# A change to a kernel

A Trainium2 kernel in raw Bass. Each change is traced through the code before it is run; then its result is given, and at the end why.

## The inputs

From the reference program:

~~~python
kernel_name = 'mk_prb_d4_jaxref_r8_529f4b'
~~~

The reference program's inputs, by name, type and shape:

~~~text
L0_attn_x: float32 [2, 1024, 128]
L0_attn_Wq: float32 [8, 128, 128]
L0_attn_bq: float32 [8, 128]
L0_attn_Wk: float32 [8, 128, 128]
L0_attn_bk: float32 [8, 128]
L0_attn_Wv: float32 [8, 128, 128]
L0_attn_bv: float32 [8, 128]
L0_attn_Wo: float32 [8, 128, 128]
L0_attn_bo: float32 [8, 128]
L0_attn_ln1_s: float32 [8, 128]
L0_attn_ln1_b: float32 [8, 128]
L0_attn_Wf1: float32 [8, 128, 512]
L0_attn_bf1: float32 [8, 512]
L0_attn_Wf2: float32 [8, 512, 128]
L0_attn_bf2: float32 [8, 128]
L0_attn_ln2_s: float32 [8, 128]
L0_attn_ln2_b: float32 [8, 128]
L0_ffn_in_proj_w: float32 [384, 128]
L0_ffn_in_proj_b: float32 [384]
L0_ffn_out_proj_w: float32 [128, 128]
L0_ffn_out_proj_b: float32 [128]
L0_ffn_ln1_g: float32 [128]
L0_ffn_ln1_b: float32 [128]
L0_ffn_ln2_g: float32 [128]
L0_ffn_ln2_b: float32 [128]
L0_ffn_w_group: float32 [128, 4]
L0_ffn_b_group: float32 [4]
L0_ffn_w_expert: float32 [4, 128, 2]
L0_ffn_b_expert: float32 [4, 2]
L0_ffn_w1: float32 [8, 128, 256]
L0_ffn_b1: float32 [8, 256]
L0_ffn_w2: float32 [8, 256, 128]
L0_ffn_b2: float32 [8, 128]
L1_attn_Wq: float32 [128, 128]
L1_attn_Wk: float32 [128, 128]
L1_attn_Wv: float32 [128, 128]
L1_attn_Wf: float32 [128, 256]
L1_attn_g_norm_w: float32 [32]
L1_attn_Wo: float32 [128, 128]
L1_ffn_gate_w: float32 [8, 128]
L1_ffn_W1: float32 [8, 128, 128]
L1_ffn_b1: float32 [8, 128]
L1_ffn_W2: float32 [8, 128, 128]
L1_ffn_b2: float32 [8, 128]
L2_attn_W_in: float32 [128, 512]
L2_attn_conv_w: float32 [256, 1, 4]
L2_attn_conv_b: float32 [256]
L2_attn_W_x: float32 [256, 33]
L2_attn_W_dt: float32 [1, 256]
L2_attn_b_dt: float32 [256]
L2_attn_A_log: float32 [256, 16]
L2_attn_D_param: float32 [256]
L2_attn_W_out: float32 [256, 128]
L2_ffn_gate_w: float32 [14, 128]
L2_ffn_w1: float32 [14, 128, 256]
L2_ffn_b1: float32 [14, 256]
L2_ffn_w2: float32 [14, 256, 128]
L2_ffn_b2: float32 [14, 128]
L3_attn_Wq: float32 [128, 128]
L3_attn_bq: float32 [128]
L3_attn_Wk: float32 [128, 128]
L3_attn_bk: float32 [128]
L3_attn_Wv: float32 [128, 128]
L3_attn_bv: float32 [128]
L3_attn_Wo: float32 [128, 128]
L3_attn_bo: float32 [128]
L3_ffn_w_gate: float32 [352, 128]
L3_ffn_w_up: float32 [352, 128]
L3_ffn_w_down: float32 [128, 352]
~~~

## The kernel

This version passes the check below. Parts that the changes do not touch are left out, as marked.

~~~python
from contextlib import ExitStack, contextmanager
import concourse.bass as bass
from concourse import mybir
F32 = mybir.dt.float32
BF16 = mybir.dt.bfloat16
ALU = mybir.AluOpType
ACT = mybir.ActivationFunctionType
AX = mybir.AxisListType
P = 128
D = 128
HALVES = 2
T = 1024
N = HALVES * T
BANK = 512
BOTH = range(HALVES)
# ... lines 16 to 23 left out
        first = self.base + len(self.lead)
# ... lines 25 to 32 left out
class Core:
    def __init__(self, nc, ctx):
        self.nc, self.ctx, self.taken = nc, ctx, []
# ... lines 36 to 39 left out
        self.at = [0, 0, 0, 0]
        self.quad = [ctx.enter_context(nc.psum_tensor(f"quad{h}", [P, 2 * T], F32)) for h in BOTH]
        self.slot = [[self.quad[h][:, k * T:(k + 1) * T] for k in range(2)] for h in BOTH]
# ... lines 43 to 47 left out
        self.ident = self.sb("ident", [P, P])
# ... lines 49 to 52 left out
    def sb(self, name, shape, dt=F32, ctx=None):
        return (ctx or self.ctx).enter_context(self.nc.sbuf_tensor(name, shape, dt))
    def sem(self, name):
        self.taken.append(self.nc.alloc_semaphore(name))
        return self.taken[-1]
# ... lines 58 to 66 left out
        self.at = [s.end for s in steps]
# ... lines 68 to 76 left out
def norms_pe(core, pe, items, S, ready=None):
    nc, (spe, sact, sdve, _) = core.nc, S
# ... lines 79 to 86 left out
    nc, (spe, sact, sdve, _) = core.nc, S
# ... lines 88 to 92 left out
        nc.scalar.activation(core.sq[h], core.slot[h][s[1]], ACT.Ln, bias=core.eps[eps][:, :]).then_inc(core.act_done[h], 1)
    for h, src, s, i, pre in items:
        act.wait_ge(core.act_done[h], sact.value(pre + "log", i))
        nc.scalar.activation(core.sq[h], core.sq[h], ACT.Exp, scale=-0.5).then_inc(core.act_done[h], 1)
def norm_pe(core, pe, streams, src, s, S, ready=None):
# ... lines 98 to 100 left out
def norm_dve(core, dve, h, out, s, S, i=0, pre=""):
    nc, (spe, sact, sdve, _) = core.nc, S
    dve.wait_ge(core.act_done[h], sact.value(pre + "rstd", i))
    nc.vector.tensor_tensor(out, core.slot[h][s[0]], core.sq[h], ALU.mult).then_inc(core.dve_done[h], 1)
def start(core, x_in):
    nc = core.nc
    S = spe, sact, sdve, spool = core.begin("centre var", "square log rstd", "scaled",
# ... lines 108 to 111 left out
        def _(sp):
            sp.dma_start(core.x[:, :], x_in).then_inc(x_landed, 16)
# ... lines 114 to 129 left out
        def _(pe):
            pe.wait_ge(x_landed, 16)
            pe.wait_ge(core.pool_done[1], spool.value("centre_w"))
            norm_pe(core, pe, BOTH, lambda h: half(core.x, h), (0, 1), S)
        @block.scalar
        def _(act):
            norm_act(core, act, BOTH, 1e-5, (0, 1), S)
        @block.vector
        def _(dve):
            for h in BOTH:
                norm_dve(core, dve, h, half(core.xn, h), (0, 1), S)
def residual_norm(core):
    nc = core.nc
    S = spe, sact, sdve, spool = core.begin("centre var", "square log rstd", "scaled", "")
    with nc.Block() as block:
        @block.tensor
        def _(pe):
            norm_pe(core, pe, BOTH, lambda h: half(core.x, h), (0, 1), S)
        @block.scalar
        def _(act):
            norm_act(core, act, BOTH, 1e-5, (0, 1), S)
        @block.vector
        def _(dve):
            for h in BOTH:
                norm_dve(core, dve, h, half(core.xn, h), (0, 1), S)
# ... lines 155 to 160 left out
        self.slot = [[core.slot[s // 2][s % 2][:, k * TS:(k + 1) * TS] for k in range(2)] for s in EVERY]
# ... lines 162 to 165 left out
def linear_blocks(core, w_att, w_f1, w_f2, cols):
# ... lines 167 to 174 left out
    S = spe, sact, sdve, spool = [Steps(0, text, B) for text in (
# ... lines 176 to 180 left out
        core.sem(n) for n in ("att_landed", "f1_landed", "f2_landed", "cols_landed", "cols_ready"))
    with ExitStack() as ctx:
        sb = lambda name, shape, dt=F32: core.sb(name, shape, dt, ctx)
# ... lines 184 to 192 left out
        sums = per_stream("sums", 2)
        totals = per_stream("totals", 2)
        def segments(engine, segment, enter=None, leave=None):
            fixed = lambda i: lambda c: col[:, i, c:c + 1]
            now, ahead = (lambda c: near[:, 0, c:c + 1]), (lambda c: near[:, 1, c:c + 1])
# ... lines 198 to 209 left out
        with nc.Block() as block:
# ... lines 211 to 282 left out
            def _(dve):
# ... lines 284 to 287 left out
                def segment(att, i, ca, net, j, cn):
# ... lines 289 to 295 left out
                    for s in att:
                        dve.wait_ge(done[s], sdve.value("Q", i))
                        dve.wait_ge(st.pe_done[s], spe.value("v", i))
                        nc.vector.scalar_tensor_tensor(out=mk[s][:, :], in0=st.slot[s][0], scalar=ca(BV), in1=k[s][:, :],
                                                       op0=ALU.add, op1=ALU.mult, accum_out=sums[s][:, 1:2]).then_inc(done[s], 1)
                    for s in att:
                        dve.wait_ge(done[s], sdve.value("kv", i))
                    for s in att:
                        nc.vector.tensor_tensor(totals[s][:, :], sums[att[0]][:, :], sums[att[1]][:, :], ALU.add).then_inc(done[s], 1)
                    for s in att:
# ... lines 306 to 308 left out
                        nc.vector.reciprocal(mk[s][:, :], mk[s][:, :]).then_inc(done[s], 1)
# ... lines 310 to 326 left out
                def enter(i):
                    nc.vector.tensor_copy(near[:, :, :], col[:, bass.ds(i, 2), :]).then_inc(cols_ready, 1)
# ... lines 329 to 336 left out
            def _(pool):
                done = st.pool_done
                for s in EVERY:
                    pool.wait_ge(st.dve_done[s], sdve.value("n2affine", B - 1))
                    x = core.x[:, s * TS:(s + 1) * TS]
                    nc.gpsimd.tensor_tensor(x, x, cur[s][:, :], ALU.add).then_inc(done[s], 1)
HEADS, HD = 16, 8
GROUPS, GH = 4, 4
KT = T // P
# ... lines 346 to 358 stand in the diff
        wv = sb("wv", [P, D])
        col = sb("colqk", [P, 2])
        vb = sb("vb", [P, D])
        full = [[sb(f"full{h}{i}", [P, T]) for i in range(2)] for h in BOTH]
# ... lines 363 to 374 stand in the diff
                sp.dma_start(col[:, :], cols).then_inc(att_w, 16)
                sp.dma_start(wv[:, :], w_v).then_inc(att_w, 16)
                sp.dma_start(vb[:, :], v_bias.partition_broadcast(P)).then_inc(att_w, 16)
                for h in BOTH:
                    for i, (dram, parts, n) in enumerate(((q_dram, Q_PARTS, "q"), (k_dram, K_PARTS, "k"))):
                        sp.wait_ge(core.dve_done[h], sdve.value(f"{n}2"))
                        rows = dram[h].rearrange("g j (t d) x -> t (g j) d x", d=HD)
                        for t, p in enumerate(parts):
                            sp.dma_start(rows[t], part[h][i][p][:, :]).then_inc(stacked, 16)
                    sp.wait_ge(core.dve_done[h], sdve.value("v"))
                    for g in range(GROUPS):
                        sp.dma_start(v_dram[h, g], v[h][:, :, g * GH * HD:(g + 1) * GH * HD]).then_inc(stacked, 16)
                sp.wait_ge(stacked, HALVES * (2 * TERMS + GROUPS) * 16)
            @block.tensor
            def _(pe):
                pe.wait_ge(att_w, 64)
# ... lines 391 to 394 left out
                for h in BOTH:
                    x = half(core.xn, h)
                    pe.wait_ge(core.act_done[h], sact.value("q"))
                    for t in range(KT):
# ... lines 399 to 402 left out
            def _(act):
                act.wait_ge(att_w, 64)
                for h in BOTH:
                    for i, n in enumerate("qk"):
                        act.wait_ge(core.pe_done[h], spe.value(n))
                        nc.scalar.activation(full[h][i][:, :], core.slot[h][i][:, :], ACT.Identity,
                                             bias=col[:, i:i + 1]).then_inc(core.act_done[h], 1)
            @block.vector
            def _(dve):
                dve.wait_ge(att_w, 64)
                for h in BOTH:
                    done = core.dve_done[h]
                    for i, n in enumerate("qk"):
# ... lines 416 to 420 left out
                            nc.vector.tensor_tensor(f[:, :], f[:, :], p[m][:, :], ALU.subtract).then_inc(done, 1)
                            dve.wait_ge(done, sdve.value(f"{n}r{m}"))
                            nc.vector.tensor_copy(p[m + 1][:, :], f[:, :]).then_inc(done, 1)
                    dve.wait_ge(core.pe_done[h], spe.value("v"))
# ... lines 425 to 623 stand in the diff
    out_w, cols_landed = core.sem("out_w"), core.sem("out_cols")
    with ExitStack() as ctx:
        sb = lambda name, shape, dt=F32: core.sb(name, shape, dt, ctx)
        w = sb("wout", [P, GROUPS, D])
        col = sb("colout", [P, 3])
        res = [sb(f"res{h}", [P, T]) for h in BOTH]
        with nc.Block() as block:
            @block.sync
            def _(sp):
                sp.dma_start(col[:, :], cols).then_inc(cols_landed, 16)
                sp.wait_ge(core.pool_done[1], spool.value("w_zero"))
                for j in range(GH):
                    sp.dma_start(w[32 * j:32 * j + HD, :, :], w_out[j]).then_inc(out_w, 16)
            @block.gpsimd
            def _(pool):
                for h in BOTH:
                    if h:
                        pool.wait_ge(core.pool_done[0], spool.value("w_zero"))
                    nc.gpsimd.memset(w[:, :, :], 0.0).then_inc(core.pool_done[h], 1)
            @block.tensor
            def _(pe):
                pe.wait_ge(out_w, GH * 16)
                for h in BOTH:
                    product(nc, core.slot[h][0], [(w[:, g, :], mixed[h][:, g, :]) for g in range(GROUPS)]).then_inc(core.pe_done[h], 1)
                norm_pe(core, pe, BOTH, lambda h: res[h][:, :], (0, 1), S,
                        ready=lambda h: pe.wait_ge(core.dve_done[h], sdve.value("res")))
            @block.scalar
            def _(act):
                norm_act(core, act, BOTH, 1e-5, (0, 1), S)
# ... lines 653 to 663 left out
TILES = N // P
def chained(eng, chained_steps, base=0):
    count = [base]
    def link(ins):
        count[0] += 1
        ins.then_inc(chained_steps, 1)
        eng.wait_ge(chained_steps, count[0])
# ... lines 671 to 684 left out
        self.load, self.store, self.gpsimd, self.logits, self.rest, self.scalar, self.vector, self.logits_copied = (
            programs[n] for n in ("load", "store", "gpsimd", "logits", "rest", "scalar", "vector", "logits_copied"))
def route(core, ctx, name, src, w_router, b_router, kind, E, comb_dram, cap=None):
    nc = core.nc
    EP = 8 if E <= 8 else 16
    R = w_router.shape[1]
    BLOCKS = TILES * EP // P
    w_landed, b_landed, set_up, logits_ready = (core.sem(f"{name}_{n}") for n in ("w_landed", "b_landed", "set_up", "logits_ready"))
    steps, shifted, exps_ready = (core.sem(f"{name}_{n}") for n in ("steps", "shifted", "exps_ready"))
    counted, counts_ready, comb_ready, turned, turned_copied, stored = (
        core.sem(f"{name}_{n}") for n in ("counted", "counts_ready", "comb_ready", "turned", "turned_copied", "stored"))
    sb = lambda n, shape, dt=F32: core.sb(f"{name}_{n}", shape, dt, ctx)
# ... lines 697 to 703 left out
    top, least, total, scale = (sb(n, [P, TILES]) for n in ("top", "least", "total", "scale"))
    pairs = [sb(f"pairs{i}", [P, TILES, 4]) for i in range(4)]
    load = sb("load", [P, EP])
# ... lines 707 to 712 left out
    def store(sp):
        sp.wait_ge(turned_copied, 1)
        rows = comb_dram.rearrange("e (b t p) -> b t e p", b=BLOCKS, p=P)
# ... lines 716 to 741 left out
    def vector(dve):
# ... lines 743 to 750 left out
        if kind == "groups":
            G = R - E
            group, expert = logits[:, :, 0:G], logits[:, :, G:R]
            first, second = (expert.rearrange("p t (g e) -> p t g e", e=2)[:, :, :, e] for e in range(2))
# ... lines 755 to 805 left out
    return Route(load=load_router, store=store, gpsimd=gpsimd, logits=find_logits, rest=rest, scalar=scalar, vector=vector,
                 logits_copied=steps)
def experts(core, name, src, w1, w2, b2, comb_dram, func, router):
# ... lines 809 to 813 left out
    hidden_ready, hidden_read, weighted, summed = (core.sem(f"{name}_{n}") for n in ("hidden_ready", "hidden_read", "weighted", "summed"))
    with ExitStack() as ctx:
        sb = lambda n, shape, dt=F32: core.sb(f"{name}_{n}", shape, dt, ctx)
# ... lines 817 to 822 left out
        ring = core.slot[0]
# ... lines 824 to 846 left out
            def _(pool):
                routing.gpsimd(pool)
# ... lines 849 to 914 left out
def layer_0_output(core, cols, x1):
    nc = core.nc
    S = spe, sact, sdve, spool = core.begin("centre var", "square log rstd", "res scaled affine join", "")
# ... lines 918 to 923 left out
            def _(sp):
                sp.dma_start(col[:, :], cols).then_inc(landed, 16)
            @block.tensor
            def _(pe):
                pe.wait_ge(core.dve_done[0], sdve.value("res"))
                pe.wait_ge(core.dve_done[1], sdve.value("res"))
                norm_pe(core, pe, BOTH, lambda h: res[h][:, :], (0, 1), S)
            @block.scalar
            def _(act):
                norm_act(core, act, BOTH, 1e-5, (0, 1), S)
# ... lines 934 to 946 left out
CHUNK = 64
CH = T // CHUNK
# ... lines 949 to 951 left out
    sb = lambda n, shape: core.sb(n, shape, F32, ctx)
# ... lines 953 to 955 left out
        "after": sb("m_after", [P, P]),
        "first": sb("m_first", [P, P]),
        "ends": sb("m_ends", [P, 2]),
        "heads": sb("m_heads", [P, P]),
# ... lines 960 to 963 left out
        def _(sp):
            for to, w in loads:
                sp.dma_start(to, w).then_inc(landed, 16)
            sp.wait_ge(landed, 16 * len(loads))
# ... lines 968 to 985 left out
def slot_attention_half(core, half_no, wt, wq, m, out):
    nc = core.nc
    GT = KT
    name = f"g{half_no}"
    sem = lambda n: core.sem(f"{name}_{n}")
    raw_ready, raw_copied = sem("raw_ready"), sem("raw_copied")
    with ExitStack() as ctx:
        sb = lambda n, shape, dt=F32: core.sb(f"{name}_{n}", shape, dt, ctx)
        raw = sb("raw", [P, GT, 512])
# ... lines 995 to 1000 left out
        qt = sb("qt", [P, T])
        kt = sb("kt", [P, GH4, T])
# ... lines 1003 to 1013 left out
            def _(pool):
                nc.gpsimd.memset(kt[:, :, :], 0.0).then_inc(cleared, 1)
                nc.gpsimd.memset(Skt[:, :, :], 0.0).then_inc(cleared, 1)
# ... lines 1017 to 1037 left out
                        last = nc.tensor.matmul(core.quad[i][:, t * 512 + HM:(t + 1) * 512], m["after"][:, :], f[:, tile, :],
                                                start=True, stop=True, skip_group_check=True)
# ... lines 1040 to 1276 left out
            def _(sp):
                sp.dma_start(wo[:, :], a["A1_wo"]).then_inc(landed, 16)
                for h in range(GH4):
                    sp.dma_start(gain[32 * h:32 * h + 32, :], a["A1_gain"]).then_inc(landed, 16)
            @block.tensor
            def _(pe):
                for h in BOTH:
                    pe.wait_ge(core.act_done[h], sact.value("square"))
                    product(nc, core.slot[h][0], [(m["heads"][:, :], core.sq[h])]).then_inc(core.pe_done[h], 1)
                pe.wait_ge(landed, 16 * (1 + GH4))
                for h in BOTH:
                    pe.wait_ge(core.dve_done[h], sdve.value("scaled"))
                    product(nc, core.slot[h][1], [(wo[:, :], core.cen[h])]).then_inc(core.pe_done[h], 1)
            @block.scalar
            def _(act):
                for h in BOTH:
                    nc.scalar.activation(core.sq[h], o[h][:, :], ACT.Square).then_inc(core.act_done[h], 1)
                for h in BOTH:
                    act.wait_ge(core.pe_done[h], spe.value("mean"))
                    nc.scalar.activation(core.sq[h], core.slot[h][0], ACT.Ln, bias=core.eps[1e-5][:, :]).then_inc(core.act_done[h], 1)
                    act.wait_ge(core.act_done[h], sact.value("log"))
                    nc.scalar.activation(core.sq[h], core.sq[h], ACT.Exp, scale=-0.5).then_inc(core.act_done[h], 1)
# ... lines 1299 to 1314 left out
    sem = lambda n: core.sem(f"ss_{n}")
    xd_dram = scratch("xd_dram", (HALVES, XR, T))
    with ExitStack() as ctx:
        sb = lambda n, shape, ctx=ctx: core.sb(f"ss_{n}", shape, F32, ctx)
        w_in, w_x, w_dt, w_out = sb("w_in", [P, 4 * P]), sb("w_x", [P, DD, XR]), sb("w_dt", [P, DD * P]), sb("w_out", [P, DD, D])
        cols = sb("cols", [P, DD, CONV + 3])
# ... lines 1321 to 1448 left out
        RING = 4
# ... lines 1450 to 1452 left out
        turns = [(h, s, d) for h in BOTH for s in range(NS) for d in range(DD)]
# ... lines 1454 to 1459 left out
                def _(sp):
                    for n in range(HALVES * NS):
                        h, s = n // NS, n % NS
                        if n >= 2:
                            sp.wait_ge(dbx_ready, DD * (n - 1))
                        sp.dma_start(bs[n % 2][:, :], xd_dram[h, NS + s].partition_broadcast(P)).then_inc(b_landed[n % 2], 16)
                @block.scalar
                def _(act):
                    for n, (h, s, d) in enumerate(turns):
                        if n >= RING:
                            act.wait_ge(scanned, n - RING + 1)
                        nc.scalar.activation(da[n % RING][:, :], dt[h][d][:, :], ACT.Exp, scale=neg_a[:, d, s:s + 1]).then_inc(da_ready, 1)
                @block.gpsimd
                def _(pool):
                    for n, (h, s, d) in enumerate(turns):
                        pool.wait_ge(b_landed[n // DD % 2], 16 * (n // DD // 2 + 1))
                        if n >= RING:
                            pool.wait_ge(summed, n - RING + 1)
                        nc.gpsimd.tensor_tensor(st[n % RING][:, :], u[h][d][:, :], bs[n // DD % 2][:, :], ALU.mult).then_inc(dbx_ready, 1)
# ... lines 1479 to 1535 left out
    scale = float(D) ** -0.5
    start = core.at[0]
    _, sact, sdve, _ = core.begin("", "q k v | exp turned mixed |", "| max neg recip norm | join", "", QT)
    spe = Steps(start, "q k v scores | next turned mixed | last_turned last_mixed out", QT - 1)
    core.at[0] = spe.end
# ... lines 1541 to 1545 left out
        sb = lambda n, shape: core.sb(f"ca_{n}", shape, F32, ctx)
        w, col = sb("w", [P, 4 * D]), sb("col", [P, 4])
        hide = sb("hide", [P, P])
        q, k, p, pt, mixed = ([sb(f"{n}{h}", [P, T]) for h in BOTH] for n in ("q", "k", "p", "pt", "mixed"))
# ... lines 1550 to 1554 left out
            def _(sp):
                sp.dma_start(w[:, :], w_qkvo).then_inc(landed, 16)
                sp.dma_start(col[:, :], cols).then_inc(landed, 16)
            @block.gpsimd
            def _(pool):
                link = chained(pool, built)
                link(nc.gpsimd.memset(hide[:, :], 0.0))
                link(nc.gpsimd.affine_select(out=hide[:, :], in_=hide[:, :], compare_op=ALU.is_ge, fill=-1e30,
                                             base=0, pattern=[[-1, P]], channel_multiplier=1))
# ... lines 1564 to 1659 left out
FCH = [(c, min(P, FI - c)) for c in range(0, FI, P)]
FP4_SCALE_STEPS = 4
def fp4_scales(core, link, jobs):
    nc = core.nc
    for v, r, sign, stat in jobs:
        scale, inv = stat[:, 0, :], stat[:, 1, :]
# ... lines 1666 to 1673 left out
def fp4_values(core, link, job, spare, signed=lambda: None):
# ... lines 1675 to 1678 left out
        link(core.nc.vector.scalar_tensor_tensor(out=u, in0=r, scalar=mid, in1=u, op0=ALU.is_gt, op1=ALU.add))
    link(core.nc.vector.tensor_scalar(w, r, 5.0, 2.0, ALU.is_gt, ALU.mult))
    for mid in (2.5, 3.5):
        link(core.nc.vector.scalar_tensor_tensor(out=w, in0=r, scalar=mid, in1=w, op0=ALU.is_gt, op1=ALU.add))
    link(core.nc.vector.scalar_tensor_tensor(out=u, in0=u, scalar=0.5, in1=w, op0=ALU.mult, op1=ALU.add))
# ... lines 1684 to 1689 left out
def fp4_net(core, w_gate, w_up, w_down, attention_beside):
    nc = core.nc
    name = "fp"
    sem = lambda n: core.sem(f"fp_{n}")
    WN = 2 * len(FCH) * P + FI
    HN = FT * FI // 2
    with ExitStack() as ctx:
        sb = lambda n, shape, ctx=ctx: core.sb(f"fp_{n}", shape, F32, ctx)
        IN = N + WN
# ... lines 1699 to 1707 left out
        landed, zeroed, turned, copied = sem("landed"), sem("zeroed"), sem("turned"), sem("copied")
        with ExitStack() as inner:
            raw = bufs[0][:, N:IN]
# ... lines 1711 to 1716 left out
            with nc.Block() as block:
                @block.gpsimd
                def _(pool):
                    for i in range(2):
                        at = (i * len(FCH) + 2) * P
# ... lines 1722 to 1728 left out
                def _(sp):
                    for i, w in enumerate((w_gate, w_up)):
                        for n, (c, size) in enumerate(FCH):
                            at = (i * len(FCH) + n) * P
                            sp.dma_start(raw[0:size, at:at + P], w[c:c + size, :]).then_inc(landed, 16)
                    sp.dma_start(raw[:, 2 * len(FCH) * P:], w_down).then_inc(landed, 16)
                    sp.wait_ge(landed, 16 * (2 * len(FCH) + 1))
                @block.tensor
                def _(pe):
                    for h in BOTH:
                        for t in range(FT):
                            last = nc.tensor.transpose(core.slot[h][0][:, t * P:(t + 1) * P], half(core.xn, h)[:, t * P:(t + 1) * P], core.ident[:, :])
                        last.then_inc(turned, 1)
# ... lines 1742 to 1755 left out
                def _(dve):
                    link = chained(dve, scaled)
                    for j, third in enumerate(thirds):
                        dve.wait_ge(abs_done, j + 1)
                        fp4_scales(core, link, [third])
# ... lines 1761 to 1775 left out
            with nc.Block() as block:
                @block.tensor
                def _(pe):
                    for i in range(2):
                        for n, (c, size) in enumerate(FCH):
                            at = (i * len(FCH) + n) * P
                            last = nc.tensor.transpose(core.slot[0][0][:, i * BANK + c:i * BANK + c + size], raw[0:size, at:at + P], core.ident[0:size, 0:size])
                    last.then_inc(w_turned, 1)
                    for n, (c, size) in enumerate(FCH):
                        at = 2 * len(FCH) * P + c
# ... lines 1786 to 1792 left out
                    for u in range(HALVES * FT // 2):
                        if u >= 2:
                            pe.wait_ge(h_done, u - 1)
                        for t in range(2):
                            at = (2 * u + t) * P
# ... lines 1798 to 1814 left out
                def _(act):
                    act.wait_ge(w_turned, 1)
                    for i in range(2):
                        nc.scalar.activation(gu_t[i][:, :], core.slot[0][0][:, i * BANK:i * BANK + FI], ACT.Identity).then_inc(w_copied, 1)
                    act.wait_ge(w_turned, 2)
                    for n, (c, size) in enumerate(FCH):
                        nc.scalar.activation(down_t[0:size, n, :], core.slot[0][1][0:size, n * P:(n + 1) * P], ACT.Identity).then_inc(w_copied, 1)
                    for h in BOTH:
                        act.wait_ge(w_turned, 3 + h)
                        nc.scalar.activation(half(xq, h), core.slot[1][h], ACT.Identity).then_inc(w_copied, 1)
                    for u in range(HALVES * FT // 2):
# ... lines 1826 to 1834 left out
                    for i, (h, n) in enumerate(units):
                        size = FCH[n][1]
                        act.wait_ge(h_turned, i + 1)
                        nc.scalar.activation(turned_h[h][0:size, n, :], core.slot[0][i % 2][0:size, :], ACT.Identity).then_inc(h_copied, 1)
                @block.gpsimd
                def _(pool):
                    for j, values in enumerate(hids):
                        pool.wait_ge(rounded, JOB_STEPS * j + 2)
                        pool.wait_ge(signs_done, j + 1)
                        fp4_signs(core, values).then_inc(signed, 1)
                @block.vector
                def _(dve):
                    link = chained(dve, rounded)
                    for u in range(HALVES * FT // 2):
                        h, t = divmod(2 * u, FT)
# ... lines 1850 to 1864 left out
def routed_branch_of_layer_0(core, a, scratch):
    q_dram = scratch("q_dram", (HALVES, GROUPS, GH, ROWS, T), BF16)
    k_dram = scratch("k_dram", (HALVES, GROUPS, GH, ROWS, T), BF16)
    v_dram = scratch("v_dram", (HALVES, GROUPS, P, KT, GH * HD))
# ... lines 1869 to 1878 stand in the diff
                (a["F0_router"], a["F0_router_b"], "groups", 8, comb))
        layer_0_output(core, a["F0_ln2"], x1)
def add_experts(core, name, clip=None):
    nc = core.nc
# ... lines 1883 to 1907 left out
        core = Core(nc, ctx)
# ... lines 1909 to 1928 left out
        def _(sp):
            sp.dma_start(out, core.x[:, :]).then_inc(stored, 16)
            sp.wait_ge(stored, 16)
# ... lines 1932 to 1935 left out
def kernel(**inputs):
# ... lines 1937 to 1989 left out
    scratch = lambda name, shape, dt=F32: nc.dram_tensor(name, shape, dt, kind="Internal").ap()
# ... lines 1991 to 1993 left out
~~~

## The check

Each version is built for the chip and then run in the instruction-level simulator with its race detector on. The run must end, and the outputs must be finite and agree with the reference within bounds. A version can fail by a data race, a semaphore race, a deadlock, NaN or inf, wrong values, a read of memory that it has not written, or a refusal by the build. The simulator fills memory that was never written with NaN and refuses most reads of bytes that still belong to an earlier tile.

## Change 1, to the kernel above

~~~diff
--- before.py
+++ after.py
@@ -346,13 +346,11 @@
 TERMS = 6
 Q_PARTS, K_PARTS = (0, 0, 1, 0, 2, 1), (0, 1, 0, 2, 0, 1)
 ROWS = TERMS * HD
-def attention_stacks(core, ctx):
-    return [[core.sb(f"{n}s{h}", [P, GH, T], BF16, ctx) for h in BOTH] for n in "qk"]
-def attention_inputs(core, w_qk, w_v, cols, v_bias, q_dram, k_dram, v_dram, stacks):
+def attention_inputs(core, w_qk, w_v, cols, v_bias, q_dram, k_dram, v_dram):
     nc = core.nc
     S = spe, sact, sdve, spool = core.begin(
         "q k v", "q k", "q0 qr0 q1 qr1 q2 k0 kr0 k1 kr1 k2 v", "")
-    att_w, stacked, rows_cleared = core.sem("att_w"), core.sem("stacked"), core.sem("rows_cleared")
+    att_w, stacked = core.sem("att_w"), core.sem("stacked")
     with ExitStack() as ctx:
         sb = lambda name, shape, dt=F32: core.sb(name, shape, dt, ctx)
         wqk = sb("wqk", [P, 2 * D])
@@ -363,12 +361,6 @@
         part = [[[sb(f"part{h}{i}{n}", [P, T], BF16) for n in range(3)] for i in range(2)] for h in BOTH]
         v = [sb(f"v{h}", [P, KT, D]) for h in BOTH]
         with nc.Block() as block:
-            @block.gpsimd
-            def _(pool):
-                for h in BOTH:
-                    for stack in stacks:
-                        nc.gpsimd.memset(stack[h][:, :, :], 0.0).then_inc(rows_cleared, 1)
-                pool.wait_ge(rows_cleared, 2 * HALVES)
             @block.sync
             def _(sp):
                 sp.dma_start(wqk[:, :], w_qk).then_inc(att_w, 16)
@@ -425,199 +417,220 @@
                     nc.vector.tensor_tensor(v[h][:, :, :], core.slot[h][0].rearrange("p (t d) -> p t d", d=D),
                                             vb[:, :].rearrange("p (a d) -> p a d", a=1).to_broadcast([P, KT, D]),
                                             ALU.add).then_inc(done, 1)
-def attention(core, q_dram, k_dram, v_dram, qs, ks, mixed):
+LN_EXP = "natural_log_exp_and_others"
+SETS = [(h, g) for h in BOTH for g in range(GROUPS)]
+CHUNKS = 2 * len(SETS)
+UNITS = 16
+PAIRS = UNITS // 2
+ALL = CHUNKS * UNITS
+BUFS = 3
+def attention(core, q_dram, k_dram, v_dram, mixed):
     nc = core.nc
     scale = float(HD) ** -0.5
-    UNITS = GH * KT
-    SEARCHING = 6 * GH + 2
-    MAXES = 2 * UNITS
-    RING = MAXES + 4
+    LEAD = 26
+    TURN_AT, COPY_AT = UNITS + 2, UNITS + 3
+    OUT_AT, SUMS_AT, LOG_AT = UNITS + 3, UNITS + 5, UNITS + 6
     sem = core.sem
-    ones_set, ones_landed, stack_landed, v_landed = sem("ones_set"), sem("ones_landed"), [sem(f"stack_landed{h}") for h in BOTH], [sem(f"v_landed{h}") for h in BOTH]
-    scores_ready, weights_ready, weights_used = sem("scores_ready"), sem("weights_ready"), sem("weights_used")
-    bank_ready, bank_free, maxima_found, maxima_landed = sem("bank_ready"), sem("bank_free"), sem("maxima_found"), sem("maxima_landed")
-    sums_copied, sums_inverted, heads_done = sem("sums_copied"), sem("sums_inverted"), sem("heads_done")
-    READY, COPIED = 2, 1
+    vg_set, ones_set, ones_landed, sets_landed = sem("vg_set"), sem("ones_set"), sem("ones_landed"), [sem(f"set_landed{i}") for i in range(BUFS)]
+    searched, search_read, scored, weighed = sem("searched"), sem("search_read"), sem("scored"), sem("weighed")
+    negated, turned, turned_copied, maxima_landed = sem("negated"), sem("turned"), sem("turned_copied"), [sem(f"maxima_landed{i}") for i in range(2)]
+    weights_used, out_copied, sums_ready, logs_done, inv_done, heads_done = (
+        sem(n) for n in ("weights_used", "out_copied", "sums_ready", "logs_done", "inv_done", "heads_done"))
+    LOADS = 5
+    turns = []
+    for k in range(LEAD):
+        turns.append(("search", k))
+    for r in range(ALL):
+        turns.append(("weigh", r))
+        if r + LEAD < ALL:
+            turns.append(("search", r + LEAD))
+    place = {turn: u for u, turn in enumerate(turns)}
     with ExitStack() as ctx:
         sb = lambda name, shape, dt=F32: core.sb(name, shape, dt, ctx)
-        zeros = sb("zeros", [GH, T], BF16)
-        vg = [sb(f"vg{h}", [P, KT, GH, 32]) for h in BOTH]
-        ones = sb("ones", [GH, T], BF16)
+        qs = [sb(f"qs{i}", [P, 2, T], BF16) for i in range(BUFS)]
+        ks = [sb(f"ks{i}", [P, 2, T], BF16) for i in range(BUFS)]
+        vg = [sb(f"vg{i}", [P, KT, GH, 32]) for i in range(BUFS)]
+        ones = sb("ones", [2, T], BF16)
         spread = sb("spread", [P, P])
-        weights = sb("weights", [P, 2, GH, T])
+        weights = [sb(f"weights{i}", [P, 2, 2, BANK]) for i in range(BUFS)]
         best = sb("best", [P, UNITS, 2])
         neg = sb("neg", [P, UNITS])
-        negb = [sb(f"negb{i}", [UNITS // 2, P], BF16) for i in range(2)]
-        raw = sb("raw", [P, T])
-        inv = sb("inv", [P, T])
-        score = [core.quad[0][:, i * T:(i + 1) * T] for i in range(2)]
-        out = core.quad[1][:, 0:T]
-        bank = [core.quad[1][:, T + i * BANK:T + (i + 1) * BANK] for i in range(2)]
-        def use(n, k):
-            return k + 2 if isinstance(n, int) and n < 0 else n * RING + (RING + k)
+        negb = [sb(f"negb{i}", [UNITS, P], BF16) for i in range(2)]
+        raw = [sb(f"raw{i}", [P, BANK]) for i in range(2)]
+        inv = [sb(f"inv{i}", [P, BANK]) for i in range(2)]
+        ring = [core.quad[0][:, 0:T], core.quad[0][:, T:2 * T], core.quad[1][:, 0:T]]
+        out = [core.quad[1][:, T + i * BANK:T + (i + 1) * BANK] for i in range(2)]
+        pair_of = lambda turn: ring[place[turn] % BUFS]
+        def released(eng, turn):
+            before = place[turn] - BUFS
+            if before >= 0:
+                kind, i = turns[before]
+                eng.wait_ge(search_read if kind == "search" else weighed, i + 1)
         with nc.Block() as block:
             @block.sync
             def _(sp):
-                sp.wait_ge(ones_set, 7)
-                for h in BOTH:
-                    sp.dma_start(ks[h][ROWS:ROWS + 1, :, :], ones[:, :]).then_inc(ones_landed, 16)
-                def load(h, g):
-                    sp.dma_start(qs[h][ROWS:ROWS + 1, :, :], zeros[:, :]).then_inc(stack_landed[h], 16)
-                    sp.dma_start(qs[h][0:ROWS, :, :], q_dram[h, g].rearrange("j r t -> r j t")).then_inc(stack_landed[h], 16)
-                    sp.dma_start(ks[h][0:ROWS, :, :], k_dram[h, g].rearrange("j r t -> r j t")).then_inc(stack_landed[h], 16)
-                    sp.dma_start(vg[h][:, :, :, 0:HD].rearrange("p t j d -> p (t j) d"),
-                                 v_dram[h, g].rearrange("p t (j d) -> p (t j) d", d=HD)).then_inc(v_landed[h], 16)
-                def maxima_rows(n, h):
-                    for i in range(2):
-                        sp.wait_ge(bank_free, use(n - 1, MAXES + i + 1))
-                        for j in range(2):
-                            sp.dma_start(qs[h][ROWS:ROWS + 1, 2 * i + j, :], negb[i][j * KT:(j + 1) * KT, :]).then_inc(maxima_landed, 16)
-                load(0, 0)
-                load(1, 0)
-                maxima_rows(0, 0)
-                def turn(n, h, g, more):
-                    if h == 0 or more:
-                        maxima_rows(n + 1, 1 - h)
-                    if more:
-                        sp.wait_ge(weights_used, n * KT + KT)
-                        load(h, g + 1)
-                with sp.Fori(0, GROUPS - 1) as g:
-                    for h in BOTH:
-                        turn(g * 2 + h, h, g, True)
-                for h in BOTH:
-                    turn(2 * GROUPS - 2 + h, h, GROUPS - 1, False)
+                def load(n):
+                    h, g = SETS[n]
+                    if n >= BUFS:
+                        sp.wait_ge(weights_used, 2 * PAIRS * (n - BUFS + 1))
+                    for stack, dram in ((qs, q_dram), (ks, k_dram)):
+                        for par in range(2):
+                            sp.dma_start(stack[n % BUFS][64 * par:64 * par + ROWS, :, :],
+                                         dram[h, g, 2 * par:2 * par + 2].rearrange("j r t -> r j t")).then_inc(sets_landed[n % BUFS], 16)
+                    sp.dma_start(vg[n % BUFS][:, :, :, 0:HD].rearrange("p t j d -> p (t j) d"),
+                                 v_dram[h, g].rearrange("p t (j d) -> p (t j) d", d=HD)).then_inc(sets_landed[n % BUFS], 16)
+                def maxima_rows(m):
+                    n, c = m // 2, m % 2
+                    sp.wait_ge(turned_copied, m + 1)
+                    for j in range(GH):
+                        row = 64 * (j // 2) + ROWS
+                        sp.dma_start(qs[n % BUFS][row:row + 1, j % 2, c * BANK:(c + 1) * BANK],
+                                     negb[m % 2][4 * j:4 * j + 4, :]).then_inc(maxima_landed[m % 2], 16)
+                sp.wait_ge(vg_set, BUFS)
+                load(0)
+                sp.wait_ge(ones_set, 1)
+                for i in range(BUFS):
+                    for par in range(2):
+                        row = 64 * par + ROWS
+                        sp.dma_start(ks[i][row:row + 1, :, :], ones[:, :]).then_inc(ones_landed, 16)
+                load(1)
+                load(2)
+                for m in range(CHUNKS):
+                    if m % 2 == 1 and m // 2 + 2 < len(SETS) and m // 2 + 2 >= BUFS:
+                        load(m // 2 + 2)
+                    maxima_rows(m)
             @block.gpsimd
             def _(pool):
+                for i in range(BUFS):
+                    nc.gpsimd.memset(vg[i][:, :, :, :], 0.0).then_inc(vg_set, 1)
                 nc.gpsimd.memset(ones[:, :], 1.0).then_inc(ones_set, 1)
-                nc.gpsimd.memset(zeros[:, :], 0.0).then_inc(ones_set, 1)
                 nc.gpsimd.memset(spread[:, :], 0.0).then_inc(ones_set, 1)
-                for h in BOTH:
-                    nc.gpsimd.memset(vg[h][:, :, :, HD:32], 0.0).then_inc(ones_set, 1)
-                pool.wait_ge(ones_set, 5)
-                for h in BOTH:
-                    nc.gpsimd.memset(vg[h][:, :, :, HD:HD + 1], 1.0).then_inc(ones_set, 1)
+                pool.wait_ge(vg_set, BUFS)
+                for i in range(BUFS):
+                    nc.gpsimd.memset(vg[i][:, :, :, HD:HD + 1], 1.0).then_inc(ones_set, 1)
+                pool.wait_ge(ones_set, 2 + BUFS)
                 nc.gpsimd.affine_select(out=spread[:, :].rearrange("p (j c) -> p j c", c=32),
                                         in_=spread[:, :].rearrange("p (j c) -> p j c", c=32),
                                         compare_op=ALU.not_equal, fill=1.0, base=-HD,
                                         pattern=[[-32, GH], [0, 32]], channel_multiplier=1).then_inc(ones_set, 1)
+                for m in range(CHUNKS):
+                    (h, g), c = SETS[m // 2], m % 2
+                    pool.wait_ge(inv_done, m + 1)
+                    nc.gpsimd.tensor_tensor(mixed[h][:, g, c * BANK:(c + 1) * BANK], raw[m % 2][:, :], inv[m % 2][:, :],
+                                            ALU.mult).then_inc(heads_done, 1)
             @block.tensor
             def _(pe):
-                pe.wait_ge(ones_set, 8)
-                pe.wait_ge(ones_landed, 32)
-                pe.sem_inc(bank_ready, 2)
-                def maxima(n, h, g, lo, hi):
-                    for k in range(lo, hi):
-                        j, qt, c = k // (2 * KT), k // 2 % KT, k % 2
-                        if k == 0:
-                            pe.wait_ge(stack_landed[h], g * 48 + 48)
-                        pe.wait_ge(bank_free, use(n - 1, k - 1))
-                        nc.tensor.matmul(bank[k % 2], qs[h][:, j, qt * P:(qt + 1) * P], ks[h][:, j, c * BANK:(c + 1) * BANK],
-                                         start=True, stop=True).then_inc(bank_ready, 1)
-                def turned(n):
-                    for i in range(2):
-                        pe.wait_ge(bank_free, use(n - 1, MAXES + i - 1))
-                        pe.wait_ge(maxima_found, n + 1)
-                        nc.tensor.transpose(bank[i][0:UNITS // 2, 0:P], neg[:, i * UNITS // 2:(i + 1) * UNITS // 2],
-                                            core.ident[:, :]).then_inc(bank_ready, 1)
-                def scores(n, h, kt, j):
-                    if kt == 0 and j == 0:
-                        pe.wait_ge(maxima_landed, n * 64 + 64)
-                    pe.wait_ge(weights_ready, n * UNITS + (kt * GH + j - 2 + 1 + READY))
-                    for c in range(2):
-                        last = nc.tensor.matmul(score[j % 2][:, c * BANK:(c + 1) * BANK], ks[h][:, j, kt * P:(kt + 1) * P],
-                                                qs[h][:, j, c * BANK:(c + 1) * BANK], start=True, stop=True)
-                    last.then_inc(scores_ready, 1)
-                def weighted(n, h, g, kt, c):
-                    if kt == 0 and c == 0:
-                        pe.wait_ge(v_landed[h], g * 16 + 16)
-                        pe.wait_ge(sums_copied, n + COPIED)
-                    if c == 0:
-                        pe.wait_ge(weights_ready, n * UNITS + (kt * GH + GH + READY))
+                def search(k):
+                    m, i = divmod(k, UNITS)
+                    n, qt, slot, c = m // 2, 4 * (m % 2) + i // 4, i // 2 % 2, i % 2
+                    if i == 0 and m % 2 == 0:
+                        pe.wait_ge(sets_landed[n % BUFS], 16 * LOADS * (n // BUFS + 1))
+                    released(pe, ("search", k))
+                    to = pair_of(("search", k))
+                    for par in range(2):
+                        rows = slice(64 * par, 64 * par + ROWS)
+                        last = nc.tensor.matmul(to[:, par * BANK:(par + 1) * BANK], qs[n % BUFS][rows, slot, qt * P:(qt + 1) * P],
+                                                ks[n % BUFS][rows, slot, c * BANK:(c + 1) * BANK], start=True, stop=True)
+                    last.then_inc(searched, 1)
+                    if k >= TURN_AT and (k - TURN_AT) % UNITS == 0:
+                        turn_maxima((k - TURN_AT) // UNITS)
+                def turn_maxima(m):
+                    pe.wait_ge(negated, m + 1)
+                    if m >= 2:
+                        pe.wait_ge(logs_done, m - 1)
+                    nc.tensor.transpose(out[m % 2][0:UNITS, 0:P], neg[:, :], core.ident[:, :]).then_inc(turned, 1)
+                def weigh(r):
+                    m, i = divmod(r, UNITS)
+                    n, c, kt, slot = m // 2, m % 2, i // 2, i % 2
+                    if i == 0:
+                        pe.wait_ge(maxima_landed[m % 2], 16 * GH * (m // 2 + 1))
+                    released(pe, ("weigh", r))
+                    to = pair_of(("weigh", r))
+                    for par in range(2):
+                        rows = slice(64 * par, 64 * par + ROWS + 1)
+                        last = nc.tensor.matmul(to[:, par * BANK:(par + 1) * BANK], ks[n % BUFS][rows, slot, kt * P:(kt + 1) * P],
+                                                qs[n % BUFS][rows, slot, c * BANK:(c + 1) * BANK], start=True, stop=True)
+                    last.then_inc(scored, 1)
+                def use(p):
+                    m, kt = divmod(p, PAIRS)
+                    n = m // 2
+                    pe.wait_ge(weighed, 2 * p + 2)
+                    if kt == 0:
+                        pe.wait_ge(turned_copied, m + 1)
+                        if m >= 2:
+                            pe.wait_ge(logs_done, m - 1)
                     for j in range(GH):
-                        last = nc.tensor.matmul(out[32 * j:32 * j + 32, c * BANK:(c + 1) * BANK], vg[h][:, kt, j, :],
-                                                weights[:, kt % 2, j, c * BANK:(c + 1) * BANK], start=(kt == 0), stop=(kt == KT - 1))
-                    if c == 1:
-                        last.then_inc(weights_used, 1)
-                def sums(n, first):
-                    pe.wait_ge(sums_copied, n + 1 + COPIED)
-                    for c in range(2):
-                        pe.wait_ge(bank_free, use(n, first + c - 1))
-                        nc.tensor.matmul(bank[c], spread[:, :], raw[:, c * BANK:(c + 1) * BANK], start=True, stop=True).then_inc(bank_ready, 1)
-                def turn(n, h, g, more):
-                    ahead = h == 0 or more
-                    g2 = g if h == 0 else g + 1
-                    searched = 0
-                    for kt in range(KT):
-                        for j in range(GH):
-                            scores(n, h, kt, j)
-                            if kt and j % 2:
-                                weighted(n, h, g, kt - 1, j // 2)
-                            if ahead and kt:
-                                upto = min(((kt - 1) * GH + j + 1) * MAXES // SEARCHING, MAXES)
-                                maxima(n + 1, 1 - h, g2, searched, upto)
-                                searched = upto
-                                if kt == KT - 1 and j == 2:
-                                    turned(n + 1)
-                    for c in range(2):
-                        weighted(n, h, g, KT - 1, c)
-                    sums(n, MAXES + 2 if ahead else 0)
-                maxima(0, 0, 0, 0, MAXES)
-                turned(0)
-                with pe.Fori(0, GROUPS - 1) as g:
-                    for h in BOTH:
-                        turn(g * 2 + h, h, g, True)
-                for h in BOTH:
-                    turn(2 * GROUPS - 2 + h, h, GROUPS - 1, False)
+                        last = nc.tensor.matmul(out[m % 2][32 * j:32 * j + 32, :], vg[n % BUFS][:, kt, j, :],
+                                                weights[p % BUFS][:, j % 2, j // 2, :], start=(kt == 0), stop=(kt == KT - 1))
+                    last.then_inc(weights_used, 1)
+                def sums(m):
+                    pe.wait_ge(out_copied, m + 1)
+                    nc.tensor.matmul(out[m % 2], spread[:, :], raw[m % 2][:, :], start=True, stop=True).then_inc(sums_ready, 1)
+                pe.wait_ge(ones_set, 3 + BUFS)
+                pe.wait_ge(ones_landed, 32 * BUFS)
+                for kind, i in turns:
+                    if kind == "search":
+                        search(i)
+                        continue
+                    weigh(i)
+                    if i + LEAD == ALL - UNITS + TURN_AT:
+                        turn_maxima(CHUNKS - 1)
+                    if i % 2 and i > 1:
+                        use(i // 2 - 1)
+                    if i >= SUMS_AT and (i - SUMS_AT) % UNITS == 0:
+                        sums((i - SUMS_AT) // UNITS)
+                use(ALL // 2 - 1)
+                sums(CHUNKS - 1)
             @block.scalar
             def _(act):
-                act.sem_inc(weights_ready, READY)
-                def turn(n):
-                    for kt in range(KT):
-                        act.wait_ge(weights_used, n * KT + kt - 1) if not isinstance(n, int) or n * KT + kt - 1 > 0 else None
-                        for j in range(GH):
-                            act.wait_ge(scores_ready, n * UNITS + (kt * GH + j + 1))
-                            nc.scalar.activation(weights[:, kt % 2, j, :], score[j % 2], ACT.Exp, scale=scale).then_inc(weights_ready, 1)
-                turn(0)
-                with act.Fori(1, 2 * GROUPS) as n:
-                    turn(n)
+                nc.scalar.preload_act_table_set(LN_EXP)
+                def copy_out(m):
+                    act.wait_ge(weights_used, PAIRS * (m + 1))
+                    if m >= 2:
+                        act.wait_ge(heads_done, m - 1)
+                    nc.scalar.activation(raw[m % 2][:, :], out[m % 2], ACT.Identity).then_inc(out_copied, 1)
+                def invert(m):
+                    act.wait_ge(sums_ready, m + 1)
+                    nc.scalar.activation(inv[m % 2][:, :], out[m % 2], ACT.Ln).then_inc(logs_done, 1)
+                    act.wait_ge(logs_done, m + 1)
+                    nc.scalar.activation(inv[m % 2][:, :], inv[m % 2][:, :], ACT.Exp, scale=-1.0).then_inc(inv_done, 1)
+                for r in range(ALL):
+                    p, slot = r // 2, r % 2
+                    if slot == 0 and p >= BUFS:
+                        act.wait_ge(weights_used, p - BUFS + 1)
+                    act.wait_ge(scored, r + 1)
+                    nc.scalar.activation(weights[p % BUFS][:, slot, :, :].rearrange("p a t -> p (a t)"), pair_of(("weigh", r)),
+                                         ACT.Exp, scale=scale).then_inc(weighed, 1)
+                    if r >= OUT_AT and (r - OUT_AT) % UNITS == 0:
+                        copy_out((r - OUT_AT) // UNITS)
+                    if r >= LOG_AT and (r - LOG_AT) % UNITS == 0:
+                        invert((r - LOG_AT) // UNITS)
+                copy_out(CHUNKS - 1)
+                invert(CHUNKS - 1)
             @block.vector
             def _(dve):
-                dve.sem_inc(bank_free, 2)
-                dve.sem_inc(sums_copied, COPIED)
-                def maxima(n, h):
-                    dve.wait_ge(maxima_found, n) if not isinstance(n, int) or n else None
-                    for k in range(MAXES):
-                        dve.wait_ge(bank_ready, use(n - 1, k + 1))
-                        nc.vector.tensor_reduce(best[:, k // 2, k % 2:k % 2 + 1], bank[k % 2], AX.X, ALU.max).then_inc(bank_free, 1)
-                    dve.wait_ge(bank_free, use(n - 1, MAXES))
-                    nc.vector.tensor_reduce(neg[:, :], best[:, :, :], AX.X, ALU.max, negate=True).then_inc(maxima_found, 1)
-                    if not isinstance(n, int) or n:
-                        dve.wait_ge(maxima_landed, n * 64)
-                    for i in range(2):
-                        dve.wait_ge(bank_ready, use(n - 1, MAXES + i + 1))
-                        nc.vector.tensor_copy(negb[i][:, :], bank[i][0:UNITS // 2, 0:P]).then_inc(bank_free, 1)
-                def turn(n, h, g, more):
-                    ahead = h == 0 or more
-                    if ahead:
-                        maxima(n + 1, 1 - h)
-                    first = MAXES + 2 if ahead else 0
-                    dve.wait_ge(weights_used, n * KT + KT)
-                    if not isinstance(n, int) or n:
-                        dve.wait_ge(heads_done, n)
-                    nc.vector.tensor_copy(raw[:, :], out).then_inc(sums_copied, 1)
-                    for c in range(2):
-                        dve.wait_ge(bank_ready, use(n, first + c + 1))
-                        nc.vector.reciprocal(inv[:, c * BANK:(c + 1) * BANK], bank[c]).then_inc(bank_free, 1)
-                    dve.wait_ge(bank_free, use(n, first + 2))
-                    dve.wait_ge(sums_copied, n + 1 + COPIED)
-                    at = mixed[h][:, g, :] if isinstance(g, int) else mixed[h][:, bass.ds(g, 1), :].rearrange("p a t -> p (a t)")
-                    nc.vector.tensor_tensor(at, raw[:, :], inv[:, :], ALU.mult).then_inc(heads_done, 1)
-                maxima(0, 0)
-                with dve.Fori(0, GROUPS - 1) as g:
-                    for h in BOTH:
-                        turn(g * 2 + h, h, g, True)
-                for h in BOTH:
-                    turn(2 * GROUPS - 2 + h, h, GROUPS - 1, False)
+                def copy_turned(m):
+                    dve.wait_ge(turned, m + 1)
+                    if m >= 2:
+                        dve.wait_ge(maxima_landed[m % 2], 16 * GH * (m // 2))
+                    nc.vector.tensor_copy(negb[m % 2][:, :], out[m % 2][0:UNITS, 0:P]).then_inc(turned_copied, 1)
+                heads = best[:, :, :].rearrange("p (a s q) c -> p a s q c", a=2, s=2)
+                for k in range(ALL):
+                    m, i = divmod(k, UNITS)
+                    qt, slot, c = i // 4, i // 2 % 2, i % 2
+                    if i == 0 and m:
+                        dve.wait_ge(negated, m)
+                    dve.wait_ge(searched, k + 1)
+                    nc.vector.tensor_reduce(heads[:, :, slot, qt, c], pair_of(("search", k)).rearrange("p (a t) -> p a t", a=2),
+                                            AX.X, ALU.max).then_inc(search_read, 1)
+                    if k >= COPY_AT and (k - COPY_AT) % UNITS == 0:
+                        copy_turned((k - COPY_AT) // UNITS)
+                    if i == UNITS - 1:
+                        dve.wait_ge(search_read, k + 1)
+                        if m:
+                            dve.wait_ge(turned, m)
+                        nc.vector.tensor_reduce(neg[:, :], best[:, :, :], AX.X, ALU.max, negate=True).then_inc(negated, 1)
+                copy_turned(CHUNKS - 1)
 def attention_output(core, w_out, cols, mixed, x1):
     nc = core.nc
     S = spe, sact, sdve, spool = core.begin("o centre var", "square log rstd", "res scaled affine", "w_zero")
@@ -1869,10 +1882,9 @@
     with ExitStack() as ctx:
         x1 = core.sb("x1", [P, N], ctx=ctx)
         with ExitStack() as inner:
-            stacks = attention_stacks(core, inner)
-            attention_inputs(core, a["F0_qk"], a["F0_v"], a["F0_qk_cols"], a["F0_v_bias"], q_dram, k_dram, v_dram, stacks)
+            attention_inputs(core, a["F0_qk"], a["F0_v"], a["F0_qk_cols"], a["F0_v_bias"], q_dram, k_dram, v_dram)
             mixed = [core.sb(f"mixed{h}", [P, GROUPS, T], ctx=inner) for h in BOTH]
-            attention(core, q_dram, k_dram, v_dram, *stacks, mixed)
+            attention(core, q_dram, k_dram, v_dram, mixed)
             attention_output(core, a["F0_out"], a["F0_out_cols"], mixed, x1)
         comb = scratch("comb0", (8, N))
         experts(core, "e0", x1, a["F0_w1"], a["F0_w2"], a["F0_b2"], comb, ACT.Relu,
~~~

### Trace

1. Hunks in order.
- The `attention_stacks` helper, its `stacks` argument, `rows_cleared` and the Pool block that zeroed the stacks are removed.
- New constants give 8 `SETS`, `CHUNKS`=16, `UNITS`=16, `PAIRS`=8, `ALL`=256 and `BUFS`=3.
- `attention` is rewritten. It has qs/ks/vg/weights ×3, negb/raw/inv ×2, a PSUM `ring` of three two-bank pairs, `out` of two banks, 21 semaphores, and unrolled streams on SP, Pool, PE, ACT and DVE.
- The caller drops the stacks.

2. Does removing the zeroing leave an unwritten read? The old matmuls read all 128 rows. The new search reads `slice(64 * par, 64 * par + ROWS)`, rows 0:48 and 64:112. Weigh adds rows 48 and 112. `load` writes the 48-row parts, `ones` writes the extra ks rows, and `maxima_rows` writes the extra qs rows. Rows 49:63 and 113:127 are never read. vg is memset whole, then column HD is set to 1. The old `pool.wait_ge(rows_cleared…)` left with its block.

3. Space. qs, ks and vg take 12,288 B each, weights 24,576 and the rest about 11 KiB, roughly 72 KiB. The old version held 32 KiB of stacks plus 32 KiB of weights and more. Usage falls.

4. Start-up counts. `vg_set` reaches 3 and SP waits for 3. `ones_set` counts ones, spread and 3 columns, so Pool's wait for 5 is the total at that point; affine_select makes 6 and PE waits `3 + BUFS`=6. SP's wait for 1 is met by the ones memset, the first incrementer on Pool's queue. `ones_landed` gets 6×16=96=`32 * BUFS`. The column memset may run beside `load(0)`, but it writes vg column 8 while the DMA writes columns 0:8, so the bytes are disjoint.

5. Layout. Head j has par=j//2 and slot=j%2, as `dram[h, g, 2 * par:2 * par + 2]` loads it. Search writes par halves to separate banks. DVE reduces [P,2,512] into `heads[:, :, slot, qt, c]`, which is [P,2]. The index (a s q) equals 4j+qt, so `negb[m % 2][4 * j:4 * j + 4, :]` holds head j's four query tiles, 512 values, for columns c*512 with c=m%2. Search uses qt=4*(m%2)+i//4, which agrees. `use` reads `weights[...][:, j % 2, j // 2, :]`, matching ACT's slot and par order. The values look right.

6. Ring. Turns 0..25 are searches, turn 26 is weigh 0, 27 search 26, 28 weigh 1. Turn 26 uses ring[2] and waits for turn 23, search 23, with `search_read`≥24. Turn 29 (search 27) waits for turn 26, `weighed`≥1. The tail turns are all weighs, each waiting three back. One reader serves each pair, so PE never writes a bank being read. PSUM forbids writes from different row tiles of one tiling mode into one bank and quadrant at once; par 0 and par 1 go to different banks, and reuse comes after a read.

7. Out bank m%2. Could transpose, output accumulation and sums collide? The order is turn(m), copy_turned(m), use of p=8m..8m+7, copy_out(m), sums(m), Ln(m), turn(m+2). `use` at kt=0 waits `turned_copied`≥m+1; copy_out waits `weights_used`≥8(m+1); sums waits `out_copied`≥m+1; turn(m+2) waits `logs_done`≥m+1. Every handover has its wait. Each j occupies its own quadrant with start at kt=0, and all spread columns receive a positive sum, so Ln is finite.

8. PE deadlock, middle trip m=2. turn_maxima(2) follows search 50, after weigh 24, and needs `logs_done`≥1. Ln(0) is at ACT r=22, after sums(0) at weigh 21, which needs copy_out(0) at r=19, which needs use(7) at weigh 17. All are earlier. It also needs `negated`≥3, after DVE reads search 47; that DVE point waits `turned`≥2, from search 34. No cycle appears.

9. SP's order. load(3) sits before maxima_rows(3) and waits `weights_used`≥16, use(15), issued at weigh 33. Weigh 33 needs maxima 2, sent earlier. Maxima 3 is needed only at weigh 48, and set 3 only at search 96, after weigh 70. In general load(n) is released at weigh 32n-63, before weigh 32n-48 needs its rows. DVE's copy_turned(5) waits for rows of chunk 3 at search 99, far later. It holds.

10. Last trips. Search-driven turns reach m=14 at k=242. The last is at i+26==258, i=232, with Ln(13) at r=230. copy_turned(14) is at k=243 and m=15 follows the loop. Odd weighs reach use(126), then use(127). sums(14) is at 245, then sums(15). ACT copies at 243 and inverts at 246 for m=14, then does m=15. Each sequence has exactly 16 or 128 members.

11. DMA semaphores. Could two rounds mix? `sets_landed` gains 80 per load, and load(n+3) waits for the uses of set n, which follow PE's wait. `maxima_landed[m % 2]` gains 64 per chunk. Chunk m+2's copy waits for chunk m's full 64, so its DMAs start afterwards. No ambiguous partial count.

12. Buffer reuse. negb is guarded by that same wait. neg waits `turned`≥m, best waits `negated`≥m. Weights pair p waits `weights_used`≥p-2. raw and inv wait `heads_done`≥m-1 in copy_out, and Ln follows on ACT; sums' read of raw ended before Ln(m-2). Row 48 of qs for set n+3 follows load(n+3), hence set n's last weigh. The chunk-1 row write touches columns 512:1024 while chunk 0's weigh reads 0:512.

13. Operands. Pool's multiply is all SBUF. Matmul row starts are 0 and 64; output starts 0, 32, 64, 96. The fp32 transpose writes [16,128] in fp32. `nc.scalar.preload_act_table_set(LN_EXP)` is new; the set name and its holding of exp and ln match the Trainium skill's ScalarE activation page, but the method itself is not in printed lines, nor is the running semaphore total. These are residual build risks.

14. Weighing. No ordering, count or layout fault was found. The riskiest access is the transpose into the `out` bank still cycling through sums and Ln, closed by `pe.wait_ge(logs_done, m - 1)`; next is the DMA row overwrite of qs, closed by load's `weights_used` wait. The forecast is that the version should pass, with a little doubt about the preload call.

Verdict before the run: it passes the check (chance of passing: 82 in 100).

### Result

The version passed the check. It also gave the right result on a Trainium2 chip.

## Why change 1 passed

A near version failed with a semaphore race:

~~~text
SemaphoreRace: PE (I-1458) waits for semaphore $114 sets_landed >= 80, which can be met by SP (I-1274) (incremented it to 16), SP (I-1275) (incremented it to 32), SP (I-1276) (incremented it to 48), SP (I-1277) (incremented it to 64), SP (I-1278) (incremented it to 80) and also by SP (I-1286) (incremented it to 96), SP (I-1287) (incremented it to 112), SP (I-1288) (incremented it to 128), SP (I-1289) (incremented it to 144), SP (I-1290) (incremented it to 160): on hardware the wait may pass after either.
~~~

From that version to this one (the hunks that bear on the fault; 4 others are left out):

~~~diff
--- before.py
+++ after.py
@@ -424,15 +424,15 @@
 PAIRS = UNITS // 2
 ALL = CHUNKS * UNITS
+BUFS = 3
 def attention(core, q_dram, k_dram, v_dram, mixed):
     nc = core.nc
     scale = float(HD) ** -0.5
     LEAD = 26
-    BUFS = 3
     TURN_AT, COPY_AT = UNITS + 2, UNITS + 3
     OUT_AT, SUMS_AT, LOG_AT = UNITS + 3, UNITS + 5, UNITS + 6
     sem = core.sem
-    vg_set, ones_set, ones_landed, sets_landed = sem("vg_set"), sem("ones_set"), sem("ones_landed"), sem("sets_landed")
+    vg_set, ones_set, ones_landed, sets_landed = sem("vg_set"), sem("ones_set"), sem("ones_landed"), [sem(f"set_landed{i}") for i in range(BUFS)]
     searched, search_read, scored, weighed = sem("searched"), sem("search_read"), sem("scored"), sem("weighed")
-    negated, turned, turned_copied, maxima_landed = sem("negated"), sem("turned"), sem("turned_copied"), sem("maxima_landed")
+    negated, turned, turned_copied, maxima_landed = sem("negated"), sem("turned"), sem("turned_copied"), [sem(f"maxima_landed{i}") for i in range(2)]
     weights_used, out_copied, sums_ready, logs_done, inv_done, heads_done = (
         sem(n) for n in ("weights_used", "out_copied", "sums_ready", "logs_done", "inv_done", "heads_done"))
@@ -477,7 +477,7 @@
                         for par in range(2):
                             sp.dma_start(stack[n % BUFS][64 * par:64 * par + ROWS, :, :],
-                                         dram[h, g, 2 * par:2 * par + 2].rearrange("j r t -> r j t")).then_inc(sets_landed, 16)
+                                         dram[h, g, 2 * par:2 * par + 2].rearrange("j r t -> r j t")).then_inc(sets_landed[n % BUFS], 16)
                     sp.dma_start(vg[n % BUFS][:, :, :, 0:HD].rearrange("p t j d -> p (t j) d"),
-                                 v_dram[h, g].rearrange("p t (j d) -> p (t j) d", d=HD)).then_inc(sets_landed, 16)
+                                 v_dram[h, g].rearrange("p t (j d) -> p (t j) d", d=HD)).then_inc(sets_landed[n % BUFS], 16)
                 def maxima_rows(m):
                     n, c = m // 2, m % 2
@@ -525,5 +525,5 @@
                     n, qt, slot, c = m // 2, 4 * (m % 2) + i // 4, i // 2 % 2, i % 2
                     if i == 0 and m % 2 == 0:
-                        pe.wait_ge(sets_landed, 16 * LOADS * (n + 1))
+                        pe.wait_ge(sets_landed[n % BUFS], 16 * LOADS * (n // BUFS + 1))
                     released(pe, ("search", k))
                     to = pair_of(("search", k))
~~~

The easiest place to break is the completion count of the set loads. SP issues `load(0)`, then `load(1)` and `load(2)`, with no wait for the first to land. Five DMAs of 16 make 80 per load.

In the near version all loads raised one `sets_landed`. PE's wait for 80 could then be met partly by the DMAs of `load(1)`. The message names exactly this: I-1274 to I-1278 raise it to 80, I-1286 to I-1290 to 160. The Trainium skill's DMA page says engines finish independently and that two DMAs in flight on one semaphore can pass a wait before the first has landed. It asks for one semaphore per in-flight slot.

The passing version raises `sets_landed[n % BUFS]` and waits with `16 * LOADS * (n // BUFS + 1)`. Sets 0, 1 and 2 use different semaphores. Set 3 returns to the first only after `sp.wait_ge(weights_used, 2 * PAIRS * (n - BUFS + 1))`, that is 16 uses. Those follow PE's wait for 80 in its program. No foreign increment can therefore meet that wait.

The trace in hindsight. The forecast was right. Step 11 decided it: it counted 80 per load on each slot and tied `load(n+3)` to the uses of set n. Step 13 rested on lines not printed: how `preload_act_table_set` is defined and the running semaphore total. The pass, in the check and on the chip, settles both doubts.

To carry over. When loads are issued several buffers ahead with no wait for the earlier ones to land, and the consumer waits for each load rather than for the total of all in flight, check that each buffer slot has its own DMA semaphore, and that the slot's next load waits on something that follows either the consumer's wait for the previous one or the previous one's full landing.
